# A change to a kernel

A Trainium2 kernel in raw Bass. Each change is traced through the code before it is run; then its result is given, and at the end why.

## The inputs

From the reference program:

~~~python
kernel_name = 'mk_recurrent_d1_jaxref_r8_1856e0'
~~~

The reference program's inputs, by name, type and shape:

~~~text
L0_attn_x: float32 [2, 1024, 512]
L0_attn_w_qkv: float32 [1536, 512]
L0_attn_b_qkv: float32 [1536]
L0_attn_w_out: float32 [512, 512]
L0_attn_b_out: float32 [512]
L0_ffn_w_gate: float32 [8, 170, 64]
L0_ffn_w_up: float32 [8, 170, 64]
L0_ffn_w_down: float32 [8, 64, 170]
~~~

## The kernel

This version passes the check below. Parts that the changes do not touch are left out, as marked.

~~~python
import concourse.bass as bass
from concourse import mybir
from contextlib import ExitStack
B, S, D, H = 2, 1024, 512, 32
HD = D // H
T = B * S
P = 128
KT = D // P
CH = 512
NCH = T // CH
TT = CH // P
OC = 8
HO, DO = 1366 // OC, D // OC
HID = OC * HO
HT = -(-HID // P)
GRP = HO // 2
EPS = 1e-5
TRIPLES = [(1, 2, 3), (1, 4, 5), (1, 7, 6), (2, 4, 6), (2, 5, 7), (3, 4, 7), (3, 6, 5)]
QH = 4
# ... lines 20 to 35 stand in the diff
def octonion():
    by = [[None] * OC for _ in range(OC)]
# ... lines 38 to 48 left out
QK0, V0, GU0, DN0 = 0, 2 * KT, 2 * KT + TT, 2 * KT + TT + 2 * HT
TILES = DN0 + TT
LAST = NCH - 1
LN_AT = [1, 2, 3, 6, 7]
LN_STEPS = 4 + 4 + 1 + 4 + 4
# ... lines 54 to 80 left out
STEPS = steps()
NST = len(STEPS)
COLS = [sum(w for _, _, w in blocks) for _, blocks in STEPS]
# ... lines 84 to 90 stand in the diff
PSLOTS = 5
LATE = [t % SLOTS for t in (QUADS - 3, QUADS - 2)]
def position(u, i):
# ... lines 94 to 96 left out
    if isinstance(u, int) and u == QUADS:
        return QUADS * NITEM - 1, (QUADS * NITEM - 1) % MRING
    return u * NITEM - 1 + i, (i - 1) % MRING
# ... lines 100 to 110 stand in the diff
    whole, done, out, spent = sum(m[3] for m in main) * (1 if lead else LAST_PACE), 0, [], 0
    for m in main:
        out.append(m[:3])
        done += m[3]
        while items and (spent + cost[0] / 2) * whole <= done * (sum(cost) + spent):
            spent += cost.pop(0)
# ... lines 117 to 127 stand in the diff
    r_scr = nc.dram_tensor("r_scr", [B, 2, NQ, QH, CH], f32, kind="Internal").ap()
    xf = x.rearrange("b s d -> (b s) d")
    outf = out.rearrange("b s d -> (b s) d")
    top = ExitStack()
    with top:
        def alloc(stack, name, shape, dt):
            return stack.enter_context(nc.sbuf_tensor(name, shape, dt))
        def sem(name):
            return top.enter_context(nc.semaphore(name))
        psum = top.enter_context(nc.psum_tensor("psum", [P, 8, CH], f32))
# ... lines 138 to 145 stand in the diff
        OH = alloc(top, "OH", [P, KT, D], f32r)
        OL = alloc(top, "OL", [P, KT, D], f32r)
        X16 = alloc(top, "X16", [P, 2, KT, CH], f16)
# ... lines 149 to 153 left out
        MG = alloc(ffn, "MG", [P, KT, 2, HID], f16)
        MD = alloc(ffn, "MD", [P, HT, D], f16)
# ... lines 156 to 165 left out
        s_const = sem("s_const")
        x_loaded = sem("x_loaded")
        x_tile_loaded = [sem(f"x_tile_loaded{i}") for i in range(TT)]
        w0_loaded = [sem(f"w0_loaded{i}") for i in range(KT)]
        w_loaded = [sem(f"w_loaded{i}") for i in range(4)]
        ffn_loaded = sem("ffn_loaded")
        bias_loaded = sem("bias_loaded")
# ... lines 173 to 181 left out
        asum_done = sem("asum_done")
        mean_ready = sem("mean_ready")
# ... lines 184 to 190 left out
        md_done = sem("md_done")
# ... lines 192 to 198 stand in the diff
        qk_stored = [sem(f"qk_stored{i}") for i in range(2)]
        v_stored = [sem(f"v_stored{i}") for i in range(2)]
        g_stored = [sem(f"g_stored{i}") for i in range(2)]
        def evacuated(c, p):
            return c * TILES + TILES + p + 1
# ... lines 204 to 273 left out
        one = ExitStack()
        with one:
            WH = alloc(one, "WH", [P, KT, 3 * D], f32r)
            WL = alloc(one, "WL", [P, KT, 3 * D], f32r)
            XH = alloc(one, "XH", [P, KT, CH], f32r)
            XL = alloc(one, "XL", [P, KT, CH], f32r)
# ... lines 280 to 282 left out
            wslot = [wraw[i // 2][:, i % 2 * KT * D:(i % 2 + 1) * KT * D].rearrange("p (t d) -> p t d", t=KT) for i in range(4)]
            NMDN = OC // 2 * ND
            MDn = wnat[:, 0:NMDN // 2].bitcast(bf16).rearrange("p (k i d) -> p k i d", k=OC // 2, i=OC)
# ... lines 286 to 292 stand in the diff
            var_eps = alloc(one, "var_eps", [P, TT], f32)
            std = alloc(one, "std", [P, TT], f32)
            rstd0 = alloc(one, "rstd0", [P, TT], f32)
            rstd = alloc(one, "rstd", [P, TT], f32)
# ... lines 297 to 304 stand in the diff
            NWT = 4 * KT
# ... lines 306 to 308 left out
            RING = 6
            def bank_of(p):
                return banks[2 + p % RING]
# ... lines 312 to 375 left out
            def _(sp):
                def load_weight(og):
                    src = w_qkv[og * D:(og + 1) * D, :] if og < 3 else w_out
                    sp.dma_start(wslot[og], src.rearrange("(t p) d -> p t d", p=P)).then_inc(w_loaded[og], 16)
# ... lines 380 to 388 stand in the diff
                def chunk(c):
                    sp.wait_ge(xt_done, c * KT + KT)
                    sp.dma_start(xin[:], xf[bass.ds((c + 1) * CH, CH), :].rearrange("(t p) d -> p t d", p=P)).then_inc(x_loaded, 16)
# ... lines 392 to 395 left out
                for kt in range(KT):
                    sp.dma_start(wslot[0][:, :, kt * P:(kt + 1) * P], w_qkv[0:D, kt * P:(kt + 1) * P].rearrange("(t p) d -> p t d", p=P)
                                 ).then_inc(w0_loaded[kt], 16)
# ... lines 399 to 403 left out
                for r in range(2):
# ... lines 405 to 415 stand in the diff
            @block.gpsimd
# ... lines 417 to 461 stand in the diff
                    act.wait_ge(tt_done, n + 1)
                    src = banks[n % 2].bitcast(bf16)[:, 0:OC * (GRP + 1)].rearrange("p (j g o) -> p j g o", g=2, o=GRP + 1)
                    nc.scalar.activation(TTs[:, w, jq * (OC // 2):(jq + 1) * (OC // 2), :].rearrange("p j (g o) -> p j g o", g=2),
                                         src[:, :, :, 0:GRP], ACT.Identity).then_inc(tt_copied, 1)
                def place_down(i):
                    for k in range(OC):
                        j, sign = OCT[k][i]
                        rows = slice(DO * (k % 2), DO * (k % 2 + 1))
                        nc.scalar.mul(MDn[rows, k // 2, i, :], dtern[rows, j, :], sign).then_inc(mdn_done, 1)
# ... lines 471 to 486 left out
                def high_weight(n):
                    act.wait_ge(wt_done, n + 1)
                    nc.scalar.activation(weight(n)[2], banks[2 + n % RING], ACT.Identity).then_inc(wh_done, 1)
# ... lines 490 to 495 left out
                act.wait_ge(asum_done, 1)
                for w in range(2):
                    nc.scalar.activation(gtern[:, w].rearrange("p g j d -> p (g j d)"), GN[:, w].rearrange("p g j d -> p (g j d)"), ACT.Abs,
# ... lines 499 to 507 stand in the diff
                later = beside_of(0)
# ... lines 509 to 526 left out
            def _(dve):
                chain = [0]
                def link(ins):
                    chain[0] += 1
                    ins.then_inc(dve_prep, 1)
                    dve.wait_ge(dve_prep, chain[0])
# ... lines 533 to 541 stand in the diff
                        dve.wait_ge(v_stored[t % 2], c * (TT // 2 * 16) + t // 2 * 16 + 16)
                        nc.vector.tensor_tensor(v_stage[t % 2][:].rearrange("p (q d h) -> p q h d", q=NQ, h=QH),
                                                bank_of(V0 + t).rearrange("p (q h d) -> p q h d", q=NQ, h=QH),
                                                bv_row[:].rearrange("p (q h d) -> p q h d", q=NQ, h=QH), ALU.add).then_inc(evac_done, 1)
# ... lines 546 to 562 left out
                def low_weight(n):
                    dve.wait_ge(wh_done, n + 1)
                    og, kt, hi, lo = weight(n)
                    nc.vector.tensor_tensor(lo, banks[2 + n % RING], hi.bitcast(f32), ALU.subtract).then_inc(wl_done, 1)
# ... lines 567 to 569 left out
                    dve_split(dve, 0, kt)
# ... lines 571 to 576 stand in the diff
                link(nc.vector.tensor_tensor(gu_scale[:], mean[:, 0:1], mean[:, 1:2], ALU.mult))
                link(nc.vector.tensor_scalar(ffn_scale[:], gu_scale[:], mean[:, 2:3], 1.0 / (X_SCALE * X_SCALE * H_SCALE), ALU.mult, ALU.mult))
                link(nc.vector.tensor_scalar(nhalf[:], mean[:], -0.5, None, ALU.mult))
# ... lines 580 to 618 left out
            def _(pe):
# ... lines 620 to 650 left out
                def transpose_weight(n):
# ... lines 652 to 658 left out
                    for t in range(TT):
                        last = nc.tensor.transpose(banks[2 + n % RING][:, t * P:(t + 1) * P], wslot[og][:, t, kt * P:(kt + 1) * P], identf[:])
                    last.then_inc(wt_done, 1)
# ... lines 662 to 665 left out
                    pe_transpose(pe, 0, kt)
# ... lines 667 to 675 stand in the diff
                        return
                    pe.wait_ge(tern_gu, 2)
                    for n in range(2 * TT_AT.index(m), 2 * TT_AT.index(m) + 2):
# ... lines 679 to 681 left out
                        dst = banks[n % 2].bitcast(bf16)
# ... lines 683 to 721 left out
        two = ExitStack()
        with two:
            ffn.close()
            AH = [alloc(two, f"AH{i}", [P, KT, CH], f32r) for i in range(2)]
            AL = [alloc(two, f"AL{i}", [P, KT, CH], f32r) for i in range(2)]
# ... lines 727 to 748 stand in the diff
            xres = [[x[t // 2][:, t % 2, :] for t in range(TT)] for x in xhalf]
            q_ones = sem("q_ones")
            v_ones = sem("v_ones")
            stacked = [sem(f"stacked{i}") for i in range(SLOTS)]
            max_filled = sem("max_filled")
            max_read = sem("max_read")
            max_step = sem("max_step")
            m_stacked = sem("m_stacked")
            parts_filled = sem("parts_filled")
            s_filled = sem("s_filled")
            exp_done = sem("exp_done")
# ... lines 760 to 766 left out
            num_loaded = [sem(f"num_loaded{i}") for i in range(NCH)]
            rec_loaded = [sem(f"rec_loaded{i}") for i in range(2)]
            tok_loaded = [sem(f"tok_loaded{i}") for i in range(NCH)]
# ... lines 770 to 774 left out
            gated_done = sem("gated_done")
# ... lines 776 to 782 stand in the diff
            pv_bank = banks[6]
            gated_banks = [banks[i] for i in (0, 1, 2, 3, 6)]
# ... lines 785 to 798 left out
            def _(sp):
                def load(t, s, free):
# ... lines 801 to 815 stand in the diff
                                 ).then_inc(stacked[s], 16)
# ... lines 817 to 823 stand in the diff
                                 ).then_inc(o_stored[c], 16)
                def step(t, s, ahead, lead):
# ... lines 826 to 829 left out
                    if ahead:
# ... lines 831 to 838 stand in the diff
                sp_gated(sp, LAST)
# ... lines 840 to 903 left out
                for c in range(NCH):
                    for t in range(TT):
                        if c < NCH - 1:
                            sp.wait_ge(fin_done, c * TT + t + 1)
                        else:
                            sp.wait_ge(last_done, t + 1)
                        sp.dma_start(outf[c * CH + t * P:c * CH + (t + 1) * P, :], xres[c][t]).then_inc(fin_stored, 16)
                sp.wait_ge(fin_stored, NCH * TT * 16)
            @block.gpsimd
            def _(pool):
# ... lines 914 to 927 stand in the diff
                    for n in range(NST):
                        for pair in range(2):
# ... lines 930 to 939 stand in the diff
                    act.wait_ge(pv_done, t * NST + n + 1 + PSLOTS)
                    act.wait_ge(o_stored[c], t * 16 + 16)
                    nc.scalar.activation(osum[c][:], pv_bank, ACT.Copy).then_inc(o_copied, 1)
                act_gated(act, LAST, gated_bank, lambda p: None)
                def high(c):
# ... lines 945 to 958 left out
            def _(dve):
                def read_max(t, i, s):
                    at, bank = position(t, i)
# ... lines 962 to 968 stand in the diff
                    if n == 1 and masked_tile(qb, k0, keys):
                        dve.wait_ge(s_const, CONSTS)
                        dve.wait_ge(max_read, at - 1 + MRING)
                        nc.vector.tensor_tensor_reduce(out=mshown[at % 2][:, 0:keys], in0=m_bank[bank][:, 0:keys], in1=ahead[:, CH - keys:], scale=1.0,
                                                       scalar=LOWEST, op0=ALU.add, op1=ALU.max, accum_out=dst.rearrange("p h q -> p (h q)")
                                                       ).then_inc(max_read, 1)
                        return
                    nc.vector.tensor_reduce(dst, m_bank[bank][:, 0:n * keys].rearrange("p (n k) -> p n k", n=n), AX.X, ALU.max
                                            ).then_inc(max_read, 1)
                def parts(t, s):
                    dve.wait_ge(max_read, position(t, NITEM - 1)[0] + 1 + MRING)
# ... lines 980 to 990 stand in the diff
                        read_max(t, i, t)
                        if (t, i) == (0, NITEM - 1):
                            parts(0, 0)
# ... lines 994 to 1010 left out
                def low(c):
# ... lines 1012 to 1017 left out
                def finish(c):
                    dve.wait_ge(tok_loaded[c], (1 + TT // 2) * 16)
# ... lines 1020 to 1035 stand in the diff
                normalise(0)
                low(0)
# ... lines 1038 to 1041 left out
                for c in range(2):
                    dve.wait_ge(o_stored[c], QUADS * 16 + 16)
# ... lines 1044 to 1049 left out
            def _(pe):
                def fill_max(t, i, s):
                    at, bank = position(t, i)
                    if i == 0:
                        if isinstance(t, int) and t == 0:
                            pe.wait_ge(q_ones, SLOTS * 2 * 16)
# ... lines 1056 to 1065 stand in the diff
                    masked = masked_tile(qb, k0, keys) and n > 1
                    rows, half = slice(u * HALF, u * HALF + ROWS_MAX), slice(u * HALF, (u + 1) * HALF)
                    tile = m_bank[bank][:, 0:n * keys].rearrange("p (n k) -> p n k", n=n)
                    for hh in range(n):
                        last = nc.tensor.matmul(tile[:, hh, :], Qs[s][rows, pair + hh, qb * P:(qb + 1) * P], Ks[s][rows, pair + hh, k0:k0 + keys],
                                                start=(hh == 0), stop=not masked and hh == n - 1)
                    if masked:
                        for r in range(2):
                            last = nc.tensor.matmul(tile[:, :, keys - P:], unit[half, r], causal[half, r].unsqueeze(1).to_broadcast([HALF, n, P]),
                                                    start=False, stop=(r == 1))
# ... lines 1076 to 1081 stand in the diff
                            rows = slice(u * HALF, u * HALF + ROWS_ALL)
                            last = nc.tensor.matmul(s_bank[pair][:, u, at:at + cols], Ks[s][rows, pair, kb * P:(kb + 1) * P],
                                                    Qs[s][rows, pair, (c + 1) * CH - cols:(c + 1) * CH], start=(at == 0), stop=n not in DIAG)
                    if n in DIAG:
                        apart = max(blocks[-1][1] // P, 1)
                        for r in range(2):
                            for u in range(2):
                                half = slice(u * HALF, (u + 1) * HALF)
                                squares = s_bank[pair][:, u, :].rearrange("p (a q) -> p a q", q=P)[:, 0:(len(blocks) - 1) * apart + 1:apart, r * HALF:(r + 1) * HALF]
                                last = nc.tensor.matmul(squares, causal[half, r], unit[half, 0, 0:HALF].unsqueeze(1).to_broadcast([HALF, len(blocks), HALF]),
                                                        start=False, stop=(r == 1))
                    last.then_inc(s_filled, 1)
                def products(t, n, s):
                    c, blocks = STEPS[n]
                    pe.wait_ge(exp_done, t * (2 * NST) + 2 * n + 2 + 2)
                    if blocks[0][0] == 0 and not (isinstance(t, int) and t == 0 and c == 0):
                        pe.wait_ge(o_copied, t * 2 + c)
                    for kb, at, cols in blocks:
                        for h in range(QH):
                            last = nc.tensor.matmul(pv_bank[32 * h:32 * h + 32, CH - cols:CH], Vs[s][:, kb, h::QH],
# ... lines 1102 to 1108 stand in the diff
                        elif kind == "products":
                            products(t + a, b, (s + a) % SLOTS)
                        else:
                            fill_max(t + a, b, (s + a) % SLOTS)
                def free(c, p):
                    if p - GU0 >= FRING:
                        pe.wait_ge(evac_done, evacuated(c, p - FRING))
# ... lines 1116 to 1130 left out
                for c in range(NCH):
# ... lines 1132 to 1136 left out
                    for t in range(TT):
# ... lines 1138 to 1140 left out
                        for kt in range(KT):
                            nc.tensor.matmul(bank, high[:, kt, tok], OH[:, kt, :], start=(kt == 0), stop=False)
                            nc.tensor.matmul(bank, high[:, kt, tok], OL[:, kt, :], start=False, stop=False)
                            last = nc.tensor.matmul(bank, low[:, kt, tok], OH[:, kt, :], start=False, stop=(kt == KT - 1))
                        last.then_inc(proj_done, 1)
def alibi_parts():
    import numpy as np
# ... lines 1148 to 1156 stand in the diff
    import concourse.bacc as bacc
    from concourse.bass_utils import run_bass_kernel_spmd
    nc = bacc.Bacc("TRN2", target_bir_lowering=False, num_devices=1)
# ... lines 1160 to 1166 stand in the diff
    return r.results[0]["out"]
~~~

## The check

Each version is built for the chip and then run in the instruction-level simulator with its race detector on. The run must end, and the outputs must be finite and agree with the reference within bounds. A version can fail by a data race, a semaphore race, a deadlock, NaN or inf, wrong values, a read of memory that it has not written, or a refusal by the build. The simulator fills memory that was never written with NaN and refuses most reads of bytes that still belong to an earlier tile.

## Change 1, to the kernel above

~~~diff
--- before.py
+++ after.py
@@ -20,16 +20,19 @@
 NQ = H // QH
 QUADS = B * NQ
 KB = S // P
-TERM_Q = [0, 0, 1]
-TERM_K = [0, 1, 0]
-ROWS_QK = HD * len(TERM_Q)
-ROWS_MAX = ROWS_QK + 2
+ROWS_QK = 3 * HD
+ROWS_MAX = ROWS_QK + 3
 ROWS_ALL = ROWS_MAX + 2
 HALF = P // 2
 PAIRS = QH // 2
+QK_BOUND = 2.0 ** 13
+QK_LARGEST = 2.0 ** 7
+M_SCALE = 2.0 ** 15
+EXPONENT = 0x7F800000
+HALF_BIAS = 127 << 22
 SLOTS = 3
 INV_SCALE = 4.0
-MASKED = -1.0e9 * INV_SCALE
+MASKED = -1.0e9 * INV_SCALE * QK_LARGEST * QK_LARGEST
 LOWEST = -3.0e38
 X_SCALE = 256.0
 H_SCALE = 2.0 ** -19
@@ -84,7 +87,7 @@
 DIAG = [n for n, (c, blocks) in enumerate(STEPS) if blocks[0][0] >= 4 * c]
 ENDS = [max(n for n, st in enumerate(STEPS) if st[0] == c) for c in range(S // CH)]
 LEAD = 11
-CONSTS = 13
+CONSTS = 15
 PARTS_COST = 900
 LAST_PACE = 0.7
 LAG = 3
@@ -100,11 +103,11 @@
 def interleave(first, ahead, lead):
     main = []
     for n in range(NST):
-        main += [("scores", 0, (n, pair), COLS[n] + P * len(STEPS[n][1]) * (n in DIAG)) for pair in range(2)]
         if n >= LAG:
             main.append(("products", 0, n - LAG, 4 * COLS[n - LAG]))
         elif not first:
             main.append(("products", -1, NST + n - LAG, 4 * COLS[NST + n - LAG]))
+        main += [("scores", 0, (n, pair), COLS[n] + P * len(STEPS[n][1]) * (n in DIAG)) for pair in range(2)]
     items = [(1, i) for i in range(LEAD, NITEM)] if ahead else []
     items += [(2, i) for i in (range(LEAD) if lead else [ROWS_AT])] if ahead else []
     cost = [PARTS_COST if i == ROWS_AT else MAXT[i - (i > ROWS_AT)][3] * MAXT[i - (i > ROWS_AT)][5] + 64 for _, i in items]
@@ -117,11 +120,11 @@
             out.append(("maximum", *items.pop(0)))
     return out + [("maximum", *x) for x in items]
 def program(nc, x, w_qkv, b_qkv, w_out, b_out, w_gate, w_up, w_down, alibi, out):
-    f32, f32r, bf16, f16 = mybir.dt.float32, mybir.dt.float32r, mybir.dt.bfloat16, mybir.dt.float16
+    f32, f32r, bf16, f16, i32 = mybir.dt.float32, mybir.dt.float32r, mybir.dt.bfloat16, mybir.dt.float16, mybir.dt.int32
     ALU, ACT, AX = mybir.AluOpType, mybir.ActivationFunctionType, mybir.AxisListType
-    q_scr = nc.dram_tensor("q_scr", [B, 2, D, S], f32, kind="Internal").ap()
-    k_scr = nc.dram_tensor("k_scr", [B, 2, D, S], f32, kind="Internal").ap()
-    a_scr = nc.dram_tensor("a_scr", [H, 4, S], f32, kind="Internal").ap()
+    q_scr = nc.dram_tensor("q_scr", [B, 2, D, S], f16, kind="Internal").ap()
+    k_scr = nc.dram_tensor("k_scr", [B, 2, D, S], f16, kind="Internal").ap()
+    c_scr = nc.dram_tensor("c_scr", [ROWS_MAX - ROWS_QK, PAIRS, S], f16, kind="Internal").ap()
     v_scr = nc.dram_tensor("v_scr", [T, D], f32, kind="Internal").ap()
     g_scr = nc.dram_tensor("g_scr", [T, D], f32, kind="Internal").ap()
     o_scr = nc.dram_tensor("o_scr", [B, 2, NQ, P, CH], f32, kind="Internal").ap()
@@ -138,8 +141,10 @@
         banks = [psum[:, i, :] for i in range(8)]
         identf = alloc(top, "identf", [P, P], f32)
         identb = alloc(top, "identb", [P, P], bf16)
+        ident16 = alloc(top, "ident16", [P, P], f16)
         causal = alloc(top, "causal", [P, 2, P], bf16)
         unit = alloc(top, "unit", [P, 2, P], bf16)
+        exp_scale = alloc(top, "exp_scale", [P, 1], f32)
         ahead = alloc(top, "ahead", [P, CH], bf16)
         ones = alloc(top, "ones", [P, P], f32)
         primer = alloc(top, "primer", [P, 16], f32)
@@ -192,7 +197,9 @@
         tile_done = sem("tile_done")
         evac_done = sem("evac_done")
         q1_done = sem("q1_done")
-        alibi_kept = sem("alibi_kept")
+        scale_ready = sem("scale_ready")
+        c_stored = sem("c_stored")
+        q3_done = sem("q3_done")
         sig_done = sem("sig_done")
         hh_done = sem("hh_done")
         hl_done = sem("hl_done")
@@ -286,7 +293,8 @@
             TTs = wnat[:, NMDN // 2:NMDN // 2 + ND].bitcast(bf16).rearrange("p (w j o) -> p w j o", w=2, j=OC)
             dneg = MDn[:, 0]
             gneg = TTs[0:GRP, 1].rearrange("p j o -> p (j o)")[:, 0:NG // 2]
-            qk_stage = [alloc(one, f"qk_stage{i}", [P, 2, CH], f32r) for i in range(2)]
+            qk_stage = [alloc(one, f"qk_stage{i}", [P, 2, CH], f16) for i in range(2)]
+            rest = [alloc(one, f"rest{i}", [P, CH], f32) for i in range(2)]
             v_stage = [alloc(one, f"v_stage{i}", [P, D], f32) for i in range(2)]
             stats = alloc(one, "stats", [P, TT, 6], f32)
             moments = alloc(one, "moments", [P, TT, 2], f32)
@@ -297,8 +305,17 @@
             newton = alloc(one, "newton", [P, 2, TT], f32)
             bq_col = alloc(one, "bq_col", [P, 2 * KT], f32)
             bv_row = alloc(one, "bv_row", [P, D], f32)
-            asum = alloc(one, "asum", [P, 3], f32)
+            asum = alloc(one, "asum", [P, 7], f32)
             mean = alloc(one, "mean", [P, 3], f32)
+            bound = alloc(one, "bound", [P, 2], f32)
+            root = alloc(one, "root", [P, 2], f32)
+            qk_scale = alloc(one, "qk_scale", [P, 2], f32)
+            both = alloc(one, "both", [P, 1], f32)
+            inverse = alloc(one, "inverse", [P, 1], f32)
+            bs_col = alloc(one, "bs_col", [P, 2 * KT], f32)
+            c_rows = alloc(one, "c_rows", [P, (ROWS_MAX - ROWS_QK) * PAIRS * S // P], f16)
+            squares = [MD[:, KT * i:KT * (i + 1), :].rearrange("p k d -> p (k d)").bitcast(bf16) for i in range(2)]
+            bsquares = MD[:, 2 * KT, 0:2 * KT].bitcast(bf16)
             half = alloc(one, "half", [P, 3], f32)
             nhalf = alloc(one, "nhalf", [P, 3], f32)
             gu_scale = alloc(one, "gu_scale", [P, 1], f32)
@@ -380,9 +397,9 @@
                 def store_qkv(c):
                     for m in range(2 * KT):
                         scr = q_scr if m < KT else k_scr
-                        sp.wait_ge(evac_done, evacuated(c, QK0 + m))
+                        sp.wait_ge(q3_done, c * 2 * KT + m + 1 + 2)
                         sp.dma_start(scr[bass.ds(c // 2, 1), :, (m % KT) * P:(m % KT + 1) * P, bass.ds(c % 2 * CH, CH)].rearrange("a r p t -> p (a r) t"),
-                                     qk_stage[m % 2][:].bitcast(f32)).then_inc(qk_stored[m % 2], 16)
+                                     qk_stage[m % 2][:]).then_inc(qk_stored[m % 2], 16)
                     for t in range(TT):
                         sp.wait_ge(evac_done, evacuated(c, V0 + t))
                         sp.dma_start(v_scr[bass.ds(c * CH + t * P, P), :], v_stage[t % 2][:]).then_inc(v_stored[t % 2], 16)
@@ -405,11 +422,12 @@
                     sp.dma_start(DN[DO * r:DO * (r + 1)], w_down.rearrange("j o d -> o j d")).then_inc(ffn_loaded, 16)
                 for og in range(2, 4):
                     load_weight(og)
-                sp.dma_start(a_scr, alibi).then_inc(alibi_kept, 16)
+                sp.wait_ge(scale_ready, 2)
+                sp.dma_start(c_scr.rearrange("r p t -> (r p t)").rearrange("(a t) -> a t", a=P), c_rows[:]).then_inc(c_stored, 16)
                 with sp.Fori(0, LAST) as c:
                     chunk(c)
                 store_qkv(LAST)
-                sp.wait_ge(alibi_kept, 16)
+                sp.wait_ge(c_stored, 16)
                 for i in range(2):
                     sp.wait_ge(qk_stored[i], NCH * KT * 16 + 16)
                     sp.wait_ge(v_stored[i], NCH * TT // 2 * 16 + 16)
@@ -417,45 +435,57 @@
             def _(pool):
                 nc.gpsimd.memset(identf[:], 0.0).then_inc(s_const, 1)
                 nc.gpsimd.memset(identb[:], 0.0).then_inc(s_const, 1)
+                nc.gpsimd.memset(ident16[:], 0.0).then_inc(s_const, 1)
                 nc.gpsimd.memset(causal[:], 0.0).then_inc(s_const, 1)
                 nc.gpsimd.memset(unit[:], 0.0).then_inc(s_const, 1)
                 nc.gpsimd.memset(ones[:], 1.0).then_inc(s_const, 1)
                 nc.gpsimd.memset(ahead[:], 0.0).then_inc(s_const, 1)
-                pool.wait_ge(s_const, 6)
+                pool.wait_ge(s_const, 7)
                 nc.gpsimd.affine_select(out=identf[:], in_=identf[:], compare_op=ALU.not_equal, fill=1.0, base=0,
                                         pattern=[[-1, P]], channel_multiplier=1).then_inc(s_const, 1)
                 nc.gpsimd.affine_select(out=identb[:], in_=identb[:], compare_op=ALU.not_equal, fill=1.0, base=0,
                                         pattern=[[-1, P]], channel_multiplier=1).then_inc(s_const, 1)
+                nc.gpsimd.affine_select(out=ident16[:], in_=ident16[:], compare_op=ALU.not_equal, fill=1.0, base=0,
+                                        pattern=[[-1, P]], channel_multiplier=1).then_inc(s_const, 1)
                 for u in range(2):
                     rows = slice(u * HALF, (u + 1) * HALF)
-                    pool.wait_ge(s_const, 8 + 2 * u)
+                    pool.wait_ge(s_const, 10 + 2 * u)
                     nc.gpsimd.affine_select(out=causal[rows], in_=causal[rows], compare_op=ALU.is_ge, fill=MASKED, base=0,
                                             pattern=[[HALF, 2], [-1, P]], channel_multiplier=1).then_inc(s_const, 1)
-                    pool.wait_ge(s_const, 9 + 2 * u)
+                    pool.wait_ge(s_const, 11 + 2 * u)
                     nc.gpsimd.affine_select(out=unit[rows], in_=unit[rows], compare_op=ALU.not_equal, fill=1.0, base=0,
                                             pattern=[[HALF, 2], [-1, P]], channel_multiplier=1).then_inc(s_const, 1)
-                pool.wait_ge(s_const, 12)
+                pool.wait_ge(s_const, 14)
                 nc.gpsimd.affine_select(out=ahead[:], in_=ahead[:], compare_op=ALU.is_ge, fill=MASKED, base=CH - P,
                                         pattern=[[-1, CH]], channel_multiplier=1).then_inc(s_const, 1)
                 pool.dma_start(bq_col[:], b_qkv[0:2 * D].rearrange("(t p) -> p t", p=P),
                                allow_slow_non_contiguous=True).then_inc(bias_loaded, 16)
                 pool.dma_start(bv_row[:], b_qkv[2 * D:3 * D].partition_broadcast(P)).then_inc(bias_loaded, 16)
                 nc.gpsimd.memset(primer[:, 0:1], 0.0).then_inc(evac_done, TILES)
+                nc.gpsimd.memset(primer[:, 15:16], 0.0).then_inc(q3_done, 2)
                 for i in range(2):
                     for n, ring in enumerate((qk_stored, v_stored, g_stored)):
                         nc.gpsimd.memset(primer[:, 1 + 3 * i + n:2 + 3 * i + n], 0.0).then_inc(ring[i], 16)
+                def third(c):
+                    for m in range(2 * KT):
+                        pool.wait_ge(evac_done, evacuated(c, QK0 + m))
+                        nc.gpsimd.tensor_tensor(qk_stage[m % 2][:, 1, :], rest[m % 2][:], qk_stage[m % 2][:, 0, :],
+                                                ALU.subtract).then_inc(q3_done, 1)
+                third(0)
                 pool.wait_ge(mdn_done, OC * OC)
                 pool_gated(pool, 0)
                 with pool.Fori(1, LAST) as c:
+                    third(c)
                     pool_gated(pool, c)
+                third(LAST)
             @block.scalar
             def _(act):
                 def first(c, behind=lambda m: None):
                     for m in range(2 * KT):
                         act.wait_ge(tile_done, c * TILES + QK0 + m + 1)
-                        act.wait_ge(qk_stored[m % 2], c * (KT * 16) + m // 2 * 16 + 16)
-                        nc.scalar.activation(qk_stage[m % 2][:, 0, :], bank_of(QK0 + m), ACT.Identity,
-                                             bias=bq_col[:, m:m + 1]).then_inc(q1_done, 1)
+                        act.wait_ge(q3_done, c * 2 * KT + m + 1)
+                        nc.scalar.activation(rest[m % 2][:], bank_of(QK0 + m), ACT.Identity, bias=bs_col[:, m:m + 1],
+                                             scale=qk_scale[:, m // KT:m // KT + 1]).then_inc(q1_done, 1)
                         behind(m)
                 def copy_ternary(n):
                     w, jq = divmod(n, 2)
@@ -499,9 +529,17 @@
                                          accum_out=asum[0:GRP, w:w + 1]).then_inc(asum_done, 1)
                 nc.scalar.activation(dtern[0:DO].rearrange("p j d -> p (j d)"), DN[0:DO].rearrange("p j d -> p (j d)"), ACT.Abs,
                                      accum_out=asum[0:DO, 2:3]).then_inc(asum_done, 1)
+                for kt in range(KT):
+                    act.wait_ge(w0_loaded[kt], 16)
+                act.wait_ge(w_loaded[1], 16)
+                act.wait_ge(bias_loaded, 32)
+                for i in range(2):
+                    nc.scalar.activation(squares[i], wslot[i].rearrange("p t d -> p (t d)"), ACT.Square, accum_out=asum[:, 3 + i:4 + i]).then_inc(asum_done, 1)
+                    nc.scalar.activation(bsquares[:, KT * i:KT * (i + 1)], bq_col[:, KT * i:KT * (i + 1)], ACT.Square,
+                                         accum_out=asum[:, 5 + i:6 + i]).then_inc(asum_done, 1)
                 for n in range(KT, NWT):
                     high_weight(n)
-                act.wait_ge(bias_loaded, 32)
+                act.wait_ge(scale_ready, 1)
                 first(0, behind_first)
                 for i in range(KT, ACT_DOWN):
                     place_down(i)
@@ -533,9 +571,8 @@
                 def qkv(c, behind=lambda m: None):
                     for m in range(2 * KT):
                         dve.wait_ge(q1_done, c * 2 * KT + m + 1)
-                        nc.vector.scalar_tensor_tensor(out=qk_stage[m % 2][:, 1, :], in0=bank_of(QK0 + m), scalar=bq_col[:, m:m + 1],
-                                                       in1=qk_stage[m % 2][:, 0, :].bitcast(f32), op0=ALU.add, op1=ALU.subtract
-                                                       ).then_inc(evac_done, 1)
+                        dve.wait_ge(qk_stored[m % 2], c * (KT * 16) + m // 2 * 16 + 16)
+                        nc.vector.tensor_copy(qk_stage[m % 2][:, 0, :], rest[m % 2][:]).then_inc(evac_done, 1)
                         behind(m)
                     for t in range(TT):
                         dve.wait_ge(tile_done, c * TILES + V0 + t + 1)
@@ -571,6 +608,18 @@
                 for n in range(KT, NWT):
                     low_weight(n)
                 dve.wait_ge(mean_ready, 1)
+                link(nc.vector.tensor_scalar(bound[:], banks[0][:, 3:5], (D + 1) / QK_BOUND ** 2, QK_LARGEST ** -2, ALU.mult, ALU.max))
+                link(nc.vector.reciprocal(root[:], bound[:]))
+                link(nc.vector.tensor_scalar(bound[:].bitcast(i32), root[:].bitcast(i32), 1, None, ALU.logical_shift_right))
+                link(nc.vector.tensor_scalar(root[:].bitcast(i32), bound[:].bitcast(i32), HALF_BIAS, None, ALU.add))
+                link(nc.vector.tensor_scalar(qk_scale[:].bitcast(i32), root[:].bitcast(i32), EXPONENT, None, ALU.bitwise_and))
+                for i in range(2):
+                    nc.vector.tensor_scalar(bs_col[:, KT * i:KT * (i + 1)], bq_col[:, KT * i:KT * (i + 1)], qk_scale[:, i:i + 1], None, ALU.mult)
+                link(nc.vector.tensor_tensor(both[:], qk_scale[:, 0:1], qk_scale[:, 1:2], ALU.mult))
+                link(nc.vector.reciprocal(inverse[:], both[:]))
+                nc.vector.tensor_scalar(c_rows[:], ones[:, 0:c_rows.shape[-1]], both[:, 0:1], None, ALU.mult).then_inc(scale_ready, 1)
+                link(nc.vector.tensor_scalar(root[:, 0:1], inverse[:], 1.0625 / INV_SCALE, None, ALU.mult))
+                nc.vector.tensor_scalar(exp_scale[:].bitcast(i32), root[:, 0:1].bitcast(i32), EXPONENT, None, ALU.bitwise_and).then_inc(scale_ready, 1)
                 link(nc.vector.tensor_scalar(mean[:], banks[0][:, 0:3], 1.0 / (OC * HO * DO), None, ALU.mult))
                 nc.vector.tensor_scalar(half[:], mean[:], 0.5, None, ALU.mult)
                 nc.vector.tensor_scalar(sig_scale[:], mean[:, 0:1], 1.0 / X_SCALE, None, ALU.mult)
@@ -667,9 +716,10 @@
                 for n in range(KT, NWT):
                     transpose_weight(n)
                     if n == 3 * KT:
-                        pe.wait_ge(asum_done, 4)
+                        pe.wait_ge(asum_done, 8)
                         pe.wait_ge(xl_done, 2 * KT)
-                        nc.tensor.matmul(banks[0][:, 0:3], ones[:], asum[:], start=True, stop=True).then_inc(mean_ready, 1)
+                        nc.tensor.matmul(banks[0][:, 0:5], ones[:], asum[:, 0:5], start=True, stop=False)
+                        nc.tensor.matmul(banks[0][:, 3:5], ones[:], asum[:, 5:7], start=False, stop=True).then_inc(mean_ready, 1)
                 pe.wait_ge(wl_done, NWT)
                 def transpose_ternary(m):
                     if m not in TT_AT:
@@ -727,22 +777,22 @@
             chunk_room = [alloc(two, f"chunk_room{i}", [P, KT, CH], f32) for i in range(4)]
             bo_row = alloc(two, "bo_row", [P, D], f32)
             den = alloc(two, "den", [P, NCH, P], f32)
-            Qs = [alloc(two, f"Qs{i}", [P, PAIRS, S], f32r) for i in range(SLOTS)]
-            Ks = [alloc(two, f"Ks{i}", [P, PAIRS, S], f32r) for i in range(SLOTS)]
+            QKs = [alloc(two, f"QKs{i}", [P, 2, PAIRS, S], f16) for i in range(SLOTS)]
+            Qs, Ks = ([x[:, i] for x in QKs] for i in range(2))
+            spare = [alloc(two, f"spare{i}", [P, KT, CH], f32) for i in range(3)]
             Vs = [alloc(two, f"Vs{i}", [P, KB, 2 * QH * HD], f32) for i in range(SLOTS)]
             probs = [alloc(two, f"probs{i}", [P, QH, CH], f32) for i in range(PSLOTS - 1)]
             probs.append(X16[:].rearrange("p a k t -> p (a k t)").bitcast(f32).rearrange("p (h t) -> p h t", h=QH))
             mx = [alloc(two, f"mx{i}", [P, 2, PAIRS, KB], f32) for i in range(2)]
             mx2 = [alloc(two, f"mx2{i}", [P, 2, PAIRS, KB // 2], f32) for i in range(2)]
             mshown = [alloc(two, f"mshown{i}", [P, CH], bf16) for i in range(2)]
-            mparts = alloc(two, "mparts", [P, 2, 2, 2, PAIRS * KB], f32r)
-            mrows = alloc(two, "mrows", [2 * QH * KB, P], f32)
+            mparts = alloc(two, "mparts", [P, 3, 2, PAIRS * KB], f16)
+            mrows = alloc(two, "mrows", [2 * QH * KB, P], f16)
             osum = [alloc(two, f"osum{i}", [P, CH], f32) for i in range(2)]
-            late = [x[i][:].rearrange("p h t -> p (h t)").bitcast(f32).rearrange("p (k t) -> p k t", k=KT) for i in LATE for x in (Qs, Ks)]
-            last = [x[(QUADS - 1) % SLOTS][:].rearrange("p h t -> p (h t)").bitcast(f32).rearrange("p (k t) -> p k t", k=KT) for x in (Qs, Ks)]
+            late = [QKs[i][:].rearrange("p a h t -> p (a h t)").bitcast(f32).rearrange("p (k t) -> p k t", k=KT) for i in LATE + [(QUADS - 1) % SLOTS]]
             num = [chunk_room[0][:], chunk_room[1][:], chunk_room[2][:], probs[2][:]]
-            rec = late[2:4]
-            gate = late[0:2] + last
+            rec = [spare[1][:], spare[2][:]]
+            gate = [spare[0][:]] + late
             v_room = [Vs[i][:].rearrange("p k c -> p (k c)").rearrange("p (t d) -> p t d", d=D) for i in LATE]
             xhalf = [[x[:, t:t + 2, :] for t in (0, 2)] for x in (chunk_room[3], probs[0], probs[1])]
             xhalf.insert(1, v_room)
@@ -776,7 +826,7 @@
             fin_done = sem("fin_done")
             last_done = sem("last_done")
             fin_stored = sem("fin_stored")
-            NLOAD = 2 * 2 * len(TERM_Q) + 3
+            NLOAD = 2 * (4 + 1) + 1
             MSTEP = 3
             s_bank = [psum[:, 0:2, :], psum[:, 2:4, :]]
             m_bank = [banks[4], banks[5], banks[7]]
@@ -801,15 +851,16 @@
                     if free:
                         sp.wait_ge(s_filled, (t - SLOTS) * (2 * NST) + 2 * NST)
                     b, hq = t // NQ, t % NQ
-                    for n, (qp, kp) in enumerate(zip(TERM_Q, TERM_K)):
-                        for dst, scr, part in ((Qs, q_scr, qp), (Ks, k_scr, kp)):
-                            heads = scr[bass.ds(b, 1), part, bass.ds(hq * (QH * HD), QH * HD)].rearrange("a (p u d) t -> u d (a p) t", u=2, d=HD)
-                            for u in range(2):
-                                rows = slice(u * HALF + n * HD, u * HALF + (n + 1) * HD)
-                                sp.dma_start(dst[s][rows].bitcast(f32), heads[u]).then_inc(stacked[s], 16)
-                    slopes = a_scr[bass.ds(hq * QH, QH)].rearrange("(p u) r t -> u r p t", u=2)
+                    for dst, scr, split in ((Qs, q_scr, 0), (Ks, k_scr, HD)):
+                        heads = scr[bass.ds(b, 1), :, bass.ds(hq * (QH * HD), QH * HD)].rearrange("a r (p u d) t -> u r d (a p) t", u=2, d=HD)
+                        for u in range(2):
+                            twice = dst[s][u * HALF + split:u * HALF + split + 2 * HD]
+                            once = 2 * HD - 2 * split
+                            sp.dma_start(twice.rearrange("(r d) p t -> r d p t", d=HD), heads[u]).then_inc(stacked[s], 16)
+                            sp.dma_start(dst[s][u * HALF + once:u * HALF + once + HD], heads[u, 0]).then_inc(stacked[s], 16)
+                    slopes = alibi[bass.ds(hq * QH, QH)].rearrange("(p u) r t -> u r p t", u=2)
                     for u in range(2):
-                        sp.dma_start(Ks[s][u * HALF + ROWS_QK:u * HALF + ROWS_ALL].bitcast(f32), slopes[u]).then_inc(stacked[s], 16)
+                        sp.dma_start(Ks[s][u * HALF + ROWS_QK:u * HALF + ROWS_ALL], slopes[u]).then_inc(stacked[s], 16)
                     if free:
                         sp.wait_ge(pv_done, (t - SLOTS) * NST + NST + PSLOTS)
                     sp.dma_start(Vs[s][:, :, 0:QH * HD], v_scr[bass.ds(b * S, S), bass.ds(hq * (QH * HD), QH * HD)].rearrange("(k p) c -> p k c", p=P)
@@ -817,7 +868,7 @@
                 def maximum(t, s):
                     sp.wait_ge(max_read, position(t + 1, ROWS_AT)[0] + 1 + MRING)
                     for u in range(2):
-                        sp.dma_start(Qs[s][u * HALF + ROWS_MAX:u * HALF + ROWS_ALL].bitcast(f32), mrows[u * QH * KB:(u + 1) * QH * KB]).then_inc(m_stacked, 16)
+                        sp.dma_start(Qs[s][u * HALF + ROWS_MAX:u * HALF + ROWS_ALL], mrows[u * QH * KB:(u + 1) * QH * KB]).then_inc(m_stacked, 16)
                 def store(t, c):
                     sp.wait_ge(o_copied, t * 2 + c + 1)
                     sp.dma_start(o_scr[bass.ds(t // NQ, 1), c, bass.ds(t % NQ, 1)].rearrange("a b p t -> p (a b) t"), osum[c][:]
@@ -831,8 +882,7 @@
                         maximum(t + 1, (s + 1) % SLOTS)
                 for i in range(SLOTS):
                     for u in range(2):
-                        sp.dma_start(Qs[i][u * HALF + ROWS_QK:u * HALF + ROWS_MAX].bitcast(f32), a_scr[0:PAIRS, 2:4].rearrange("p r t -> r p t")
-                                     ).then_inc(q_ones, 16)
+                        sp.dma_start(Qs[i][u * HALF + ROWS_QK:u * HALF + ROWS_MAX], c_scr).then_inc(q_ones, 16)
                 for i in range(SLOTS):
                     load(i, i, False)
                 maximum(0, 0)
@@ -914,14 +964,14 @@
                 for n, (ring, count) in enumerate(((exp_done, 2), (max_read, MRING), (pv_done, PSLOTS), (m_stacked, 32),
                                                    (o_stored[0], 16), (o_stored[1], 16))):
                     nc.gpsimd.memset(primer[:, n:n + 1], 0.0).then_inc(ring, count)
-                nc.gpsimd.memset(mparts[:, 1].bitcast(f32), 0.0).then_inc(parts_filled, 1)
+                nc.gpsimd.memset(mparts[:, 2], 0.0).then_inc(parts_filled, 1)
                 for i in range(SLOTS):
                     nc.gpsimd.memset(Vs[i][:, :, QH * HD:], 1.0).then_inc(v_ones, 1)
                 pool_gated(pool, LAST)
                 for c in range(NCH - 1):
                     for t in range(TT):
                         pool.wait_ge(gated_done, c * TT + t + 1)
-                        nc.gpsimd.tensor_tensor(xres[c][t], osum[t % 2][:], xres[c][t], ALU.add).then_inc(fin_done, 1)
+                        nc.gpsimd.tensor_tensor(xres[c][t], gate[c][:, t, :], xres[c][t], ALU.add).then_inc(fin_done, 1)
             @block.scalar
             def _(act):
                 def step(t, first, beside=lambda n: None):
@@ -930,10 +980,10 @@
                             act.wait_ge(s_filled, t * (2 * NST) + 2 * n + pair + 1)
                             act.wait_ge(pv_done, t * NST + n + 1)
                             nc.scalar.activation(probs[n % PSLOTS][:, 2 * pair:2 * pair + 2, 0:COLS[n]], s_bank[pair][:, :, 0:COLS[n]],
-                                                 ACT.Exp, scale=1.0 / INV_SCALE).then_inc(exp_done, 1)
-                        if n == LAG - 1 and not first:
+                                                 ACT.Exp, scale=exp_scale[:, 0:1]).then_inc(exp_done, 1)
+                        if n == LAG - 2 and not first:
                             copy_out(t - 1, 1, ENDS[1])
-                        if n == ENDS[0] + LAG:
+                        if n == ENDS[0] + LAG - 1:
                             copy_out(t, 0, ENDS[0])
                         beside(n)
                 def copy_out(t, c, n):
@@ -962,7 +1012,7 @@
                     dve.wait_ge(max_filled, at + 1)
                     if i == ROWS_AT:
                         dve.wait_ge(m_stacked, t * 32)
-                        nc.vector.tensor_copy(mrows[:], m_bank[bank][0:2 * QH * KB, 0:P]).then_inc(max_read, 1)
+                        nc.vector.tensor_copy(mrows[:], m_bank[bank][0:2 * QH * KB, 0:P // 2].bitcast(f16)).then_inc(max_read, 1)
                         return
                     qb, u, pair, n, k0, keys = MAXT[i - (i > ROWS_AT)]
                     dst = mx[s][:, u, pair:pair + n, qb:qb + 1] if k0 == 0 else mx2[s][:, u, pair:pair + n, qb - 4:qb - 3]
@@ -980,11 +1030,11 @@
                     back = mx[s][:].rearrange("p u h q -> p (u h) q")[:, :, 4:8]
                     nc.vector.tensor_tensor(back, back, mx2[s][:].rearrange("p u h q -> p (u h) q"), ALU.max).then_inc(max_step, 1)
                     found = mx[s][:].rearrange("p u h q -> p u (h q)")
-                    high, low = (mparts[:, 0, :, r, :] for r in range(2))
+                    high, low = (mparts[:, 0:2, r, :] for r in range(2))
                     dve.wait_ge(max_step, t * MSTEP + 1)
-                    nc.vector.tensor_scalar(high, found, -1.0, None, ALU.mult).then_inc(max_step, 1)
+                    nc.vector.tensor_scalar(high, found, -1.0 / M_SCALE, None, ALU.mult).then_inc(max_step, 1)
                     dve.wait_ge(max_step, t * MSTEP + 2)
-                    nc.vector.scalar_tensor_tensor(out=low, in0=found, scalar=-1.0, in1=high.bitcast(f32), op0=ALU.mult,
+                    nc.vector.scalar_tensor_tensor(out=low, in0=found, scalar=-1.0 / M_SCALE, in1=high, op0=ALU.mult,
                                                    op1=ALU.subtract).then_inc(max_step, 1)
                 def beside(p):
                     for t, i in early_beside(p):
@@ -1020,16 +1070,14 @@
                     for t in range(TT):
                         n = c * TT + t
                         dve.wait_ge(proj_done, n + 1)
-                        if n >= 2 + (NCH - 1) * TT:
-                            dve.wait_ge(last_done, n - 1 - (NCH - 1) * TT)
-                        elif n >= 2:
-                            dve.wait_ge(fin_done, n - 1)
+                        if n >= 2:
+                            dve.wait_ge(gated_done, n - 1)
                         nc.vector.tensor_tensor(osum[t % 2][:], banks[TT * (c % 2) + t], bo_row[:], ALU.add).then_inc(proj_read, 1)
                         dve.wait_ge(proj_read, n + 1)
-                        nc.vector.tensor_tensor(osum[t % 2][:], osum[t % 2][:], gate[c][:, t, :], ALU.mult).then_inc(gated_done, 1)
+                        nc.vector.tensor_tensor(gate[c][:, t, :], osum[t % 2][:], gate[c][:, t, :], ALU.mult).then_inc(gated_done, 1)
                         if c == NCH - 1:
                             dve.wait_ge(gated_done, n + 1)
-                            nc.vector.tensor_tensor(xres[c][t], osum[t % 2][:], xres[c][t], ALU.add).then_inc(last_done, 1)
+                            nc.vector.tensor_tensor(xres[c][t], gate[c][:, t, :], xres[c][t], ALU.add).then_inc(last_done, 1)
                 invert(0)
                 invert(1)
                 dve.wait_ge(bo_loaded, 16)
@@ -1056,10 +1104,10 @@
                         pe.wait_ge(stacked[s], stack_uses(t, s))
                     pe.wait_ge(max_read, at + 1)
                     if i == ROWS_AT:
-                        pe.wait_ge(max_step, t * MSTEP)
                         if isinstance(t, int) and t == 1:
                             pe.wait_ge(parts_filled, 1)
-                        nc.tensor.transpose(m_bank[bank][:, 0:P], mparts[:].rearrange("p f u r n -> p (f u r n)").bitcast(f32), identf[:]
+                        pe.wait_ge(max_step, t * MSTEP)
+                        nc.tensor.transpose(m_bank[bank][0:3 * QH * KB, 0:P // 2].bitcast(f16), mparts[:].rearrange("p u r n -> p (u r n)"), ident16[:]
                                             ).then_inc(max_filled, 1)
                         return
                     qb, u, pair, n, k0, keys = MAXT[i - (i > ROWS_AT)]
@@ -1076,6 +1124,8 @@
                     last.then_inc(max_filled, 1)
                 def scores(t, n, pair, s):
                     c, blocks = STEPS[n]
+                    if n == 0 and pair == 0:
+                        pe.wait_ge(m_stacked, t * 32 + 64)
                     pe.wait_ge(exp_done, t * (2 * NST) + 2 * n + pair + 1)
                     for kb, at, cols in blocks:
                         for u in range(2):
@@ -1102,7 +1152,6 @@
                                                     probs[n % PSLOTS][:, h, at:at + cols], start=(kb == 0), stop=(kb == 4 * c + 3))
                     last.then_inc(pv_done, 1)
                 def step(t, s, ahead, lead):
-                    pe.wait_ge(m_stacked, t * 32 + 64)
                     for kind, a, b in interleave(isinstance(t, int) and t == 0, ahead, lead):
                         if kind == "scores":
                             scores(t, *b, s)
@@ -1148,9 +1197,12 @@
     m = np.arange(1, H + 1, dtype=np.float32) * np.float32(8 / H)
     slopes = np.float32(1.0) / np.power(np.float32(2.0), m)
     rest = slopes[:, None] * np.arange(1 - S, 1, dtype=np.float32)[None, :] * np.float32(INV_SCALE)
-    high = (rest.view(np.uint32) & np.uint32(0xFFFFF000)).view(np.float32)
-    one = np.ones((H, S), np.float32)
-    return np.ascontiguousarray(np.stack([high, rest - high, one, one], axis=1))
+    parts = []
+    for _ in range(3):
+        parts.append(rest.astype(np.float16))
+        rest = rest - parts[-1].astype(np.float32)
+    parts += [np.full((H, S), M_SCALE, np.float16)] * 2
+    return np.ascontiguousarray(np.stack(parts, axis=1))
 _INS = ["L0_attn_x", "L0_attn_w_qkv", "L0_attn_b_qkv", "L0_attn_w_out", "L0_attn_b_out", "L0_ffn_w_gate", "L0_ffn_w_up", "L0_ffn_w_down"]
 def kernel(**inputs):
     import numpy as np
@@ -1160,7 +1212,7 @@
     arrays = {f"in_{name}": np.ascontiguousarray(inputs[name]) for name in _INS}
     args = [nc.dram_tensor(n, a.shape, mybir.dt.from_np(a.dtype), kind="ExternalInput").ap() for n, a in arrays.items()]
     arrays["alibi"] = alibi_parts()
-    alibi = nc.dram_tensor("alibi", arrays["alibi"].shape, mybir.dt.float32, kind="ExternalInput").ap()
+    alibi = nc.dram_tensor("alibi", arrays["alibi"].shape, mybir.dt.float16, kind="ExternalInput").ap()
     out = nc.dram_tensor("out", (B, S, D), mybir.dt.float32, kind="ExternalOutput").ap()
     program(nc, *args, alibi, out)
     r = run_bass_kernel_spmd(nc, [arrays], core_ids=[0])
~~~

### Trace

1. Hunks in order.
 - Constants: ROWS_QK=48, ROWS_MAX=51, ROWS_ALL=53; MASKED is scaled by 2^14; CONSTS goes 13→15.
 - `interleave`: products now precede scores.
 - Scratch: q_scr and k_scr become f16; c_scr replaces a_scr.
 - New tiles: ident16, exp_scale, rest, c_rows, bs_col, qk_scale, squares (a view of MD). asum widens to 7 columns.
 - New semaphores: scale_ready, c_stored, q3_done.
 - SP: the qk store waits on q3_done; c_rows is stored.
 - Pool: extra constants and `third(c)`.
 - ACT: `first` writes rest; four Square sums are added.
 - DVE: `tensor_copy` to f16; a scale computation.
 - PE: a 5-column sum in banks[0].
 - Phase two: QKs f16, spare, new gate/rec places, f16 mparts/mrows, new load DMAs, pointer scale for Exp, moved copy_out, moved m_stacked wait, gate multiply in place, f16 transpose.

2. Constants on Pool. Seven memsets give 7, three selects give 10. u=0 waits 10 and 11, reaching 12; u=1 waits 12 and 13, reaching 14; `ahead` waits 14 and gives 15 = CONSTS. The counts agree.

3. ring of `rest` and `qk_stage`. q3_done starts at 2. ACT waits `c * 2 * KT + m + 1`: m=0 needs 1 and m=1 needs 2, both met; m=2 needs 3, so third of m=0 has ended, and that followed the DVE copy through evac_done. At c=2, m=5 the wait is 22, so 20 thirds have ended, up to m=3 of c=2. At c=3, m=7 it is 32, so 30 thirds have ended, up to m=5. DVE writes `qk_stage[m % 2][:, 0, :]` after q1_done and after qk_stored of m-2. SP stores at c*8+m+3, when this third is done. Both halves are ordered.

4. Does evac_done still free the PSUM bank? DVE no longer reads it; ACT does, and DVE increments only after `q1_done`. The PE's reuse is therefore behind ACT's read.

5. Can Pool deadlock? third(0) stands before `mdn_done`; ACT's later place_down calls follow first(0), which needs only third(0). In the loop, third(c) follows pool_gated(c-1). ACT's loop is left out; the printed split, with gated LAST in phase two and qkv LAST in phase one, fits that order. No printed line forms a cycle.

6. Sums. asum_done was awaited at 4; four Square increments make 8. squares is MD[:, 4i:4i+4, :], 2048 columns against wslot's 4·512. ACT waits w0_loaded, w_loaded[1] and bias_loaded first, so the reads are of landed data. The PE's two matmuls share banks[0]: the first clears and writes 0:5, the second adds 5:7 onto 3:5, whose bits are set. SP loads weights 2 and 3 before its scale_ready wait, so PE can reach n=12 without SP.

7. Integer work on DVE. The Trainium skill's VectorE page says integers compute in fp32, exact only below 2^24. Does `HALF_BIAS` addition break? For root=2^14: bits 141<<23, shifted 141<<22, plus 127<<22 is 134<<23, which is 2^7, exact. Otherwise rounding touches about the lowest six bits, and the EXPONENT mask discards them. A carry only picks the adjacent power when the value is that close to it. The shift and mask are raw-bit operations. `1.0625` absorbs reciprocal error before masking.

8. Who orders bq_col and ones for DVE? mean_ready follows asum_done 8, which follows ACT's bias_loaded wait; the PE used `ones` itself. bs_col precedes linked instructions and the scale_ready increment on DVE's strict FIFO; ACT waits scale_ready 1.

9. f16 range. Q and K are bounded by 2^13; c_rows is at most 2^14; -max/2^15 is about 2^15 at worst. Each row shift is the same in numerator and denominator, so its rounding cancels. Exp's scale is 1/(4·both), and the alibi rows are multiplied by both: algebraically the old score.

10. Stacked rows. Q: split 0, rows 0–31 hold h,l and 32–47 hold h. K: split 16, once=0, rows 0–15 hold h and 16–47 hold h,l. Products are hh, lh, hl. Rows 48–50 pair c with three alibi parts; 51–52 pair the maxima with M_SCALE. DMA count per slot is 8+2+1=11=NLOAD.

11. Does `twice.rearrange("(r d) p t -> r d p t", d=HD)` address properly? It splits one contiguous run of 32 partitions, but d is then a non-leading dim stepping partitions. The Trainium skill's DMA page warns that such a pattern, left unmerged, mis-addresses on the chip. On the destination r and d merge back to one unit partition step; whether the builder merges them is not printed. Flat addressing gives the intended rows. This stays a risk.

12. Maxima. mparts has 3·2·16=96 columns; the output is 96 partitions by 128 f16, with Pool filling part 2. Even count, unit step, matching dtype: the transpose is legal. mrows reads 64 rows, and u*32+r*16+h*8+q matches the destination order. parts_filled is still awaited.

13. New order. At n=2 of quad t, PE issues products(-1, NST-1) before scores(2). ACT copies out after Exp n=1, so that product does not need ACT's later Exp. products(t,0) at n=3 waits o_copied 2t, already issued by ACT. For c=0 the final product is issued at ENDS[0]+3 before scores, and ACT waits for it after Exp ENDS[0]+2. No cycle. The m_stacked wait stands before scores(0,0), the first reader of rows 51–52.

14. Late buffers. LATE=[1,2], last slot 0. gate is spare0, slot1, slot2, slot0; each becomes free no later than the old place's slot (1,1,0,0), slot 2 before slot 0. rec is in its own memory. A QKs slot is 4096·2=8192 bytes = KT·CH·4. Loading waits are left out. osum at n waits gated_done n-1, the end of the multiply n-2; Pool reads gate[c], which nobody rewrites.

15. Space: QKs shrinks by 24 KiB and spare adds 24 KiB; qk_stage plus rest equals the old 8 KiB. The extras are small.

16. No certain fault is found. The riskiest new access is the split-partition load of step 11, which no printed line settles but whose flat rows are right. The rest/qk_stage ring is closed by the `q3_done` and `qk_stored` waits. The forecast is a pass.

Verdict before the run: it passes the check (chance of passing: 69 in 100).

### Result

The version was refused by the build.

~~~text
AssertionError: Cannot rearrange SBTensorHandle or PSumTensorHandle across different partitions
  line 1217, in kernel: program(nc, *args, alibi, out)
  line 848, in program: @block.sync
  line 887, in _: load(i, i, False)
  line 859, in load: sp.dma_start(twice.rearrange("(r d) p t -> r d p t", d=HD), heads[u]).then_inc(stacked[s], 16)
~~~

## Trying a fix

Step 11 found this access and left it open: line 859 splits `twice`, a 32-partition SBUF slice, with "(r d) p t -> r d p t". The builder refuses any such split of partitions. Each r needs its own 16-partition DMA, which raises `NLOAD` from 11 to 12+2+1=15. No other printed line splits SBUF partitions.

~~~diff
--- before.py
+++ after.py
@@ -827,5 +827,5 @@
             last_done = sem("last_done")
             fin_stored = sem("fin_stored")
-            NLOAD = 2 * (4 + 1) + 1
+            NLOAD = 2 * (6 + 1) + 1
             MSTEP = 3
             s_bank = [psum[:, 0:2, :], psum[:, 2:4, :]]
@@ -855,7 +855,8 @@
                         heads = scr[bass.ds(b, 1), :, bass.ds(hq * (QH * HD), QH * HD)].rearrange("a r (p u d) t -> u r d (a p) t", u=2, d=HD)
                         for u in range(2):
-                            twice = dst[s][u * HALF + split:u * HALF + split + 2 * HD]
                             once = 2 * HD - 2 * split
-                            sp.dma_start(twice.rearrange("(r d) p t -> r d p t", d=HD), heads[u]).then_inc(stacked[s], 16)
+                            for r in range(2):
+                                twice = u * HALF + split + r * HD
+                                sp.dma_start(dst[s][twice:twice + HD], heads[u, r]).then_inc(stacked[s], 16)
                             sp.dma_start(dst[s][u * HALF + once:u * HALF + once + HD], heads[u, 0]).then_inc(stacked[s], 16)
                     slopes = alibi[bass.ds(hq * QH, QH)].rearrange("(p u) r t -> u r p t", u=2)
~~~

Each destination is now a plain slice of 16 partitions, in the form that the kept `heads[u, 0]` DMA has, and r 0 and 1 land at `split` and `split + HD` as intended. The count of 15 equals the old `NLOAD`; `stack_uses` is left out and likely multiplies it. The refusal came while the second phase was being built, so its later code and every race are still untested: a hidden second fault is the main risk. Chance of passing: 70 in 100.

The patched version passed the check.

The pass confirms that the split view was the fault and that the check finds no second one behind it; the patched version was not run on a chip. The patch cures the fault. It gives up the merge of the two halves, h and l, into one DMA. `stack_uses` is left out, so its use of `NLOAD` was a guess, which the pass bears out. No run tested the hunk of `NLOAD` alone.

## Why change 1 failed

The deciding rule comes from the message: a rearrange of an SBUF or PSUM handle may not divide its partitions. The Trainium skill's DMA page, which step 11 cites, describes such a view as one that builds and mis-addresses; here the builder refuses the view itself. Before the change each term had its own DMA into a plain slice of HD partitions, so only the DRAM side was rearranged.

On a chip. The build refuses this version, so no program exists and nothing reaches a chip.

The trace in hindsight. Step 11 went wrong. It saw that d steps partitions and noted that no printed line shows whether the builder merges r and d back. It then closed on "Flat addressing gives the intended rows" and never asked whether the builder accepts the view at all. Whether the rows are right is a different question from whether the view is allowed.

The code gave a warning: the other printed rearranges of SBUF tiles keep `p` whole as the leading dimension, and regrouping across the leading dimension is done on the DRAM side, as in `heads`, `slopes` and `c_scr`. Step 16 then ranked the access as a mere risk beneath a pass.

The recounts of steps 3, 10, 12, 14 and 15 hold for the version that they trace; in the patched version the DMAs per slot are 15, not the 11 of step 10.

To carry over. When a change merges several DMAs into one by rearranging the SBUF side, check that the rearrange leaves the partition dimension whole; if it does not, do the regrouping on the DRAM side where that can be done, or use one DMA per partition slice and recount the semaphore total.
